# A change to a kernel

A Trainium2 kernel in raw Bass. Each change is traced through the code before it is run; then its result is given, and at the end why.

## The inputs

The reference program's inputs, by name, type and shape:

~~~text
L0_attn_x: float32 [1, 2048, 256]
L0_attn_q_a_w: float32 [682, 256]
L0_attn_q_a_ln: float32 [682]
L0_attn_q_b_w: float32 [2048, 682]
L0_attn_kv_a_w: float32 [96, 256]
L0_attn_kv_a_ln: float32 [32]
L0_attn_kv_b_w: float32 [3072, 32]
L0_attn_o_w: float32 [256, 2048]
L0_ffn_gate_w: float32 [256, 32]
L0_ffn_w_gate: float32 [32, 256, 176]
L0_ffn_w_up: float32 [32, 256, 176]
L0_ffn_w_down: float32 [32, 176, 256]
L0_ffn_sw_gate: float32 [256, 352]
L0_ffn_sw_up: float32 [256, 352]
L0_ffn_sw_down: float32 [352, 256]
L0_c: float32 [1, 256]
L0_wmod: float32 [256, 1536]
~~~

## The kernel

This version passes the check below. Parts that the changes do not touch are left out, as marked.

~~~python
from contextlib import ExitStack
import numpy as np
import concourse.bass as bass
from concourse import mybir
F32 = mybir.dt.float32
F32R = mybir.dt.float32r
I32 = mybir.dt.int32
U32 = mybir.dt.uint32
ALU = mybir.AluOpType
ACT = mybir.ActivationFunctionType
AX = mybir.AxisListType
ds = bass.ds
P = 128
S = 2048
D = 256
T = S // P
DK = D // P
H = 16
ROPE = 64
HALF = ROPE // 2
C = 32
QK = 128
V = 128
KA = ROPE + C
KS = KA + 1
QR = 682
RT = -(-QR // P)
RL = QR - (RT - 1) * P
HC = H * C
QC = 512
E = 32
TOPK = 6
GROUPS = 4
EPG = E // GROUPS
M = 176
MH = M // 2
SH = 2 * M
SLOT_TILES = S * TOPK // P + E
TILES = SLOT_TILES + 2 * T
STEPS_V = 4 * 4 + 2
SCALE = float(1.0 / np.sqrt(np.float32(QK)))
STEPS = 32
CP = 64
class Chain:
    def __init__(self, engine, semaphore):
        self.engine, self.semaphore, self.before, self.now = engine, semaphore, 0, 0
    def __call__(self, instruction):
        instruction.then_inc(self.semaphore, 1)
        self.now += 1
        self.engine.wait_ge(self.semaphore, self.before + self.now)
    def enter(self, i, each):
        self.start, self.each = self.before + self.now, each
        self.before, self.now = self.start + i * each, 0
    def leave(self, end, unit=1):
        assert self.now == self.each * unit, (self.now, self.each, unit)
        self.before, self.now = self.start + end * self.each, 0
def program(nc, a, out):
    top = ExitStack()
    with top:
        def sb(stack, name, cols, dt=F32, parts=P):
            return stack.enter_context(nc.sbuf_tensor(name, [parts, cols], dt))
# ... lines 62 to 67 left out
        slots_dram = nc.dram_tensor("expert_rows", [SLOT_TILES * P + S, D], F32, kind="Internal").ap()
        done_dram = nc.dram_tensor("expert_out", [TILES * P, D], F32, kind="Internal").ap()
# ... lines 70 to 81 left out
def mods_and_weights(nc, a, x, ident, ones, mod, wov, hT, weff, caug, cosq, sinq, k_hi, k_lo, slots_dram, cbar):
    st = ExitStack()
    with st:
        def sb(name, cols, dt=F32):
            return st.enter_context(nc.sbuf_tensor(name, [P, cols], dt))
        def pb(name, banks=1):
            return st.enter_context(nc.psum_tensor(name, [P, 512 * banks], F32))
        def sem(name):
            return st.enter_context(nc.semaphore(name))
# ... lines 91 to 162 left out
        NLW = 9
        @block.sync
        def _(sp):
            sp.sem_inc(a_mm, 2)
            sp.dma_start(x[:, :].rearrange("p (t d) -> p t d", t=T),
                         a["x"].rearrange("(t p) d -> p t d", p=P)).then_inc(ld_x, 16)
            sp.dma_start(ccol[:, 0:DK], a["c"]).then_inc(ld_mod, 16)
            sp.dma_start(wmod.rearrange("p (k n) -> p k n", k=DK),
                         a["wmod"].rearrange("(k p) n -> p k n", p=P)).then_inc(ld_mod, 16)
            sp.dma_start(wqaT[:, :].rearrange("p (k n) -> p k n", k=DK),
                         a["wqaT"].rearrange("(k p) n -> p k n", p=P)).then_inc(ld_w, 16)
            sp.dma_start(wkvT[:, :].rearrange("p (k n) -> p k n", k=DK),
                         a["wkvT"].rearrange("(k p) n -> p k n", p=P)).then_inc(ld_w, 16)
            sp.dma_start(lnkv[:, :], a["lnkv"]).then_inc(ld_w, 16)
            sp.dma_start(cosq[0:ROPE, :], a["cos"]).then_inc(ld_w, 16)
            sp.dma_start(sinq[0:ROPE, :], a["sin"]).then_inc(ld_w, 16)
            sp.dma_start(wqa[:, 0:(RT - 1) * D].rearrange("p (k n) -> p k n", n=D),
                         a["wqa"][0:(RT - 1) * P, :].rearrange("(k p) n -> p k n", p=P)).then_inc(ld_w, 16)
            sp.dma_start(wqa[0:RL, (RT - 1) * D:RT * D], a["wqa"][(RT - 1) * P:QR, :]).then_inc(ld_w, 16)
            sp.dma_start(lnq[:, :], a["lnq"]).then_inc(ld_w, 16)
            sp.dma_start(woT, a["woT"]).then_inc(ld_w, 16)
            sp.dma_start(wv, a["wv"]).then_inc(fold_ready, 16)
            sp.wait_ge(consts, 4)
            sp.dma_start(fold[ROPE:P, :].rearrange("p (h n) -> p h n", h=H)[:, :, ROPE:KA],
                         a["wk"].rearrange("p (h n) -> p h n", h=H)).then_inc(fold_ready, 16)
            with sp.Fori(0, H // 2) as trip_no:
                h = trip_no * 2
                for u in range(2):
                    sp.wait_ge(a_mm, h + u + 1)
                    sp.dma_start(wqb[:, u * QR:(u + 1) * QR],
                                 a["wqb"][:, ds((h + u) * QR, QR)]).then_inc(ld_qb[u], 16)
        @block.gpsimd
        def _(gp):
            step = Chain(gp, pool)
            step(gp.memset(ident[:, :], 0.0))
            step(gp.affine_select(out=ident[:, :], in_=ident[:, :], compare_op=ALU.not_equal, fill=1.0,
                                  base=0, pattern=[[-1, P]], channel_multiplier=1))
            step(gp.memset(ones[:, :], 1.0))
            step(gp.memset(zeros, 0.0))
            step(gp.memset(k_hi[KA:KS, :].bitcast(F32), 1.0))
            step(gp.memset(k_lo[KA:KS, :].bitcast(F32), 0.0))
            step(gp.memset(fold[:, :], 0.0))
            step(gp.memset(caug[:, :], 0.0))
            step(gp.memset(caug[:, :].rearrange("p (t n) -> p t n", t=T)[:, :, C:C + 1], 1.0))
            step(gp.tensor_copy(fold[0:ROPE, :].rearrange("p (h n) -> p h n", h=H)[:, :, 0:ROPE],
                                ident[0:ROPE, 0:ROPE].rearrange("p (h n) -> p h n", h=1).to_broadcast([ROPE, H, ROPE])))
            gp.sem_inc(consts, 4)
            rows = slots_dram.rearrange("(n p r) d -> n p (r d)", p=P, r=2)
            with gp.Fori(0, SLOT_TILES // 2) as n:
                gp.dma_start(rows[ds(n, 1), :, :].rearrange("a p n -> (a p) n"), zeros).then_inc(zeroed, 16)
            gp.wait_ge(zeroed, 16 * (SLOT_TILES // 2))
        @block.scalar
        def _(act):
            act.wait_ge(ld_mod, 32)
            act.activation(ccol[:, DK:2 * DK], ccol[:, 0:DK], ACT.Exp, scale=-1.0).then_inc(exp_c, 1)
            act.wait_ge(var_ready, 1)
            act.activation(rstd[:, :], tmp16[:, 0:T], ACT.Sqrt).then_inc(rstd_ready, 1)
            with act.Fori(0, T // 2) as trip_no:
                t = trip_no * 2
                for u in range(2):
                    act.wait_ge(ht_mm, t + u + 3)
                    act.wait_ge(kv_mm, t + u + 1)
                    act.copy(hTb[:, u * D:(u + 1) * D], pt[u][:, 0:D]).then_inc(ht_ready, 1)
                    act.copy(hT[:, :].rearrange("p (k s) -> p k s", k=DK)[:, :, ds((t + u) * P, P)],
                             pt[u][:, 0:D].rearrange("p (k s) -> p k s", k=DK)).then_inc(ht_ready, 1)
                    act.wait_ge(kv_mm, t + u + 3)
                    for c in range(2):
                        act.activation(pw[u][:, c * 512:c * 512 + 341], pw[u][:, c * 512:c * 512 + 341], ACT.Square,
                                       accum_out=ssq[:, ds((t + u) * 3 + c, 1)])
                    act.wait_ge(kv_ready, t + u + 3)
                    act.activation(junk[:, ds((t + u) * C, C)], ckv[:, ds((t + u) * KA + ROPE, C)], ACT.Square,
                                   accum_out=ssq[:, ds((t + u) * 3 + 2, 1)]).then_inc(squares_ready, 1)
            act.wait_ge(sums_ready, 2)
            act.activation(rq[:, :], tmp16[:, 0:T], ACT.Sqrt).then_inc(roots_ready, 1)
            act.activation(rc[:, :], tmp16[:, T:2 * T], ACT.Sqrt).then_inc(roots_ready, 1)
        @block.vector
        def _(v):
# ... lines 240 to 255 left out
            var = mv[:, :].rearrange("p (t n) -> p t n", n=2)[:, :, 1]
            v.tensor_scalar(tmp16[:, 0:T], var, 1e-5, None, ALU.add).then_inc(var_ready, 1)
            for c in range(3):
                v.wait_ge(mod_mm, c + 1)
# ... lines 260 to 273 left out
            with v.Fori(0, T // 2) as trip_no:
                t = trip_no * 2
                step.enter(t, 2)
                for u in range(2):
# ... lines 278 to 281 left out
                    step(v.tensor_tensor(hb, hb, mod[:, D:2 * D], ALU.mult))
                    v.tensor_tensor(hb, hb, mod[:, 0:D], ALU.add).then_inc(h_ready, 1)
                for u in range(2):
                    v.wait_ge(kv_mm, t + u + 3)
# ... lines 286 to 289 left out
            step(v.tensor_tensor(tmp16[:, 0:T], s3[:, :, 0], s3[:, :, 1], ALU.add))
            v.tensor_scalar(tmp16[:, 0:T], tmp16[:, 0:T], 1.0 / QR, 1e-6, ALU.mult, ALU.add).then_inc(sums_ready, 1)
            v.tensor_scalar(tmp16[:, T:2 * T], s3[:, :, 2], 1.0 / C, 1e-6, ALU.mult, ALU.add).then_inc(sums_ready, 1)
            v.wait_ge(roots_ready, 2)
            step(v.reciprocal(rq[:, :], rq[:, :]))
# ... lines 295 to 440 left out
def attention(nc, hT, weff, caug, cosq, sinq, k_hi, k_lo, ident, cbar):
    st = ExitStack()
    with st:
        def sb(name, cols, dt=F32):
            return st.enter_context(nc.sbuf_tensor(name, [P, cols], dt))
        def pb(name, cols=QC):
            return st.enter_context(nc.psum_tensor(name, [P, cols], F32))
        def sem(name):
            return st.enter_context(nc.semaphore(name))
# ... lines 450 to 475 left out
        vec = sem("vec")
        def beside(first, last):
            at = {s: [] for s in range(STEPS)}
            if not first:
                at[0].append(("copy", 1))
                at[1].append(("turn", 1))
            at[16].append(("copy", 0))
            at[17].append(("turn", 0))
            if not last:
                for c in range(4):
                    at[2 + c].append(("project", c))
                    at[28 + c].append(("row", c))
                for n in range(4 * T):
                    at[6 + (n * 21) // (4 * T)].append(("max", n))
            return at
        ALONE = [("project", c) for c in range(4)] + [("max", n) for n in range(4 * T)] + [("row", c) for c in range(4)]
        def x_use(h, what, last=False):
            kind, c = what
            if h is None:
                return {"project": 0, "row": 4}[kind] + c
            if last:
                return 10 * h + {1: 7, 0: 8}[c]
            return 10 * h + {"turn": {1: 7, 0: 12}.get(c), "project": 8 + c, "row": 13 + c}[kind]
        block = st.enter_context(nc.Block())
        @block.gpsimd
        def _(gp):
            for u in range(2):
                gp.memset(q_lo[u][KA:KS, :].bitcast(F32), 0.0).then_inc(zero_rows, 1)
                gp.wait_ge(zero_rows, u + 1)
            w3 = weff[:, :].rearrange("p (k n) -> p k n", k=DK)
            with gp.Fori(0, H // 2) as trip_no:
                h = trip_no * 2
                for u in range(2):
                    gp.wait_ge(q_ready, 4 * (h + u) + 1)
                    gp.tensor_copy(wq[u][:, :].rearrange("p (k n) -> p k n", k=DK),
                                   w3[:, :, ds((h + u) * KA, KA)]).then_inc(wq_ready, 1)
        @block.scalar
        def _(act):
            with act.Fori(0, H) as h:
                for s in range(STEPS):
                    n = h * STEPS + s
                    act.wait_ge(s_mm, n + 1)
                    act.wait_ge(o_mm, n + 1)
                    act.activation(prob[s % 4][:, :], p_s[s % 2][:, :], ACT.Exp, scale=SCALE).then_inc(p_ready, 1)
        @block.vector
        def _(v):
            step = Chain(v, vec)
            def project(c, g, u, use):
                tok = slice(c * QC, (c + 1) * QC)
                v.wait_ge(x_mm, use + 1)
                v.wait_ge(q_ready, 4 * g + c + 5)
                step(v.tensor_tensor(q_raw[0:KA, :], p_x[0:KA, :], cosq[0:KA, tok], ALU.mult))
                step(v.tensor_tensor(rot[HALF:ROPE, :], p_x[0:HALF, :], sinq[0:HALF, tok], ALU.mult))
                v.tensor_tensor(rot[0:HALF, :], p_x[HALF:ROPE, :], sinq[HALF:ROPE, tok], ALU.mult).then_inc(x_used, 1)
                v.wait_ge(x_used, use + 2)
                step(v.tensor_tensor(q_raw[0:ROPE, :], q_raw[0:ROPE, :], rot[0:ROPE, :], ALU.add))
                step(v.tensor_copy(q_hi[u][0:KA, tok], q_raw[0:KA, :]))
                v.tensor_tensor(q_lo[u][0:KA, tok], q_raw[0:KA, :], q_hi[u][0:KA, tok].bitcast(F32),
                                ALU.subtract).then_inc(q_ready, 1)
            def maximum(n, g):
                v.wait_ge(max_mm, 64 * g + n + 1)
                v.tensor_reduce(maxes[:, n:n + 1], p_m[n % 2][:, :], AX.X, ALU.max).then_inc(max_used, 1)
                if n == 4 * T - 1:
                    v.wait_ge(max_used, 64 * g + n + 3)
                    v.tensor_reduce(maxneg[:, :], maxes[:, :].rearrange("p (t c) -> p t c", c=4), AX.X, ALU.max,
                                    negate=True).then_inc(neg_ready, 1)
                    v.wait_ge(neg_ready, g + 1)
            def row(c, u, use):
                v.wait_ge(x_mm, use + 1)
                v.tensor_copy(q_hi[u][KA:KS, c * QC:(c + 1) * QC], p_x[KA:KS, :]).then_inc(x_used, 1)
            def copy_out(half, h):
                v.wait_ge(o_mm, STEPS * h + 16 * half + 16 + 4)
                v.tensor_copy(att_t[:, :], p_o[:, :]).then_inc(o_copied, 1)
            def turn(half, h, use):
                v.wait_ge(x_mm, use + 1)
                src = p_x[:, :].rearrange("p (b s n) -> p b s n", b=4, s=2)
                r = recip[:, :].rearrange("p (b s n) -> p b s n", b=4, s=2)
                step(v.reciprocal(r, src[:, :, :, C:C + 1]))
                dst = cbar[:, half * 8 * HC:(half + 1) * 8 * HC].rearrange("p (s b n) -> p b s n", s=2, b=4)
                v.tensor_tensor(dst[:, :, :, ds(h * C, C)], src[:, :, :, 0:C], r.to_broadcast([P, 4, 2, C]),
                                ALU.mult).then_inc(x_used, 1)
                v.wait_ge(x_used, use + 2)
            def head(h, u, first=False, last=False):
                for s, todo in beside(first, last).items():
                    for what in todo:
                        kind, c = what
                        if kind == "project":
                            project(c, h + 1, 1 - u, x_use(h, what))
                        elif kind == "max":
                            maximum(c, h + 1)
                        elif kind == "row":
                            row(c, 1 - u, x_use(h, what))
                        elif kind == "copy":
                            copy_out(c, h - c)
                        else:
                            turn(c, h - c, x_use(h, what, last))
# ... lines 572 to 591 left out
        def _(pe):
            for s, n in ((x_used, 1), (q_ready, 5), (max_used, 2), (p_ready, 2), (o_mm, 4), (o_copied, 1)):
                pe.sem_inc(s, n)
            def project(c, g, u, use):
                pe.wait_ge(wq_ready, g + 1)
                pe.wait_ge(x_used, use + 1)
                for k in range(DK):
                    last = pe.matmul(p_x[0:KA, :], wq[u][:, k * KA:(k + 1) * KA],
                                     hT[:, k * S + c * QC:k * S + (c + 1) * QC], start=(k == 0), stop=(k == DK - 1))
                last.then_inc(x_mm, 1)
            def maximum(n, g, u):
                j, kc = n // 4, n % 4
                if kc == 0:
                    pe.wait_ge(q_ready, 4 * g + j // 4 + 6)
                pe.wait_ge(max_used, 64 * g + n + 1)
                pe.matmul(p_m[n % 2][:, :], q_hi[u][0:KA, j * P:(j + 1) * P], k_hi[0:KA, kc * QC:(kc + 1) * QC],
                          start=True, stop=True).then_inc(max_mm, 1)
            def row(c, g, use):
                pe.wait_ge(neg_ready, g + 1)
                pe.wait_ge(x_used, use + 1)
                for j in range(4):
                    last = pe.matmul(p_x[KA:KS, j * P:(j + 1) * P], maxneg[:, 4 * c + j:4 * c + j + 1], ident[:, :],
                                     start=True, stop=True)
                last.then_inc(x_mm, 1)
            def turn(half, h, use):
                pe.wait_ge(o_copied, 2 * h + half + 2)
                pe.wait_ge(x_used, use + 1)
                for b in range(4):
                    last = pe.transpose(p_x[:, b * P:(b + 1) * P], att_t[:, b * P:(b + 1) * P], ident[:, :])
                last.then_inc(x_mm, 1)
            def scores(s, h, u, rows_from):
                half, kt = s // 16, s % 16
                n = STEPS * h + s
                if kt == 0:
                    pe.wait_ge(x_used, rows_from + 2 * half + 3)
                pe.wait_ge(p_ready, n + 1)
                keys = slice(kt * P, (kt + 1) * P)
                for part, (kk, qq) in enumerate(((k_hi, q_hi), (k_hi, q_lo), (k_lo, q_hi))):
                    for j in range(2):
                        c = 2 * half + j
                        last = pe.matmul(p_s[s % 2][:, j * QC:(j + 1) * QC], kk[0:KS, keys],
                                         qq[u][0:KS, c * QC:(c + 1) * QC], start=(part == 0), stop=(part == 2))
                last.then_inc(s_mm, 1)
            def weigh(s, h):
                half, kt = s // 16, s % 16
                n = STEPS * h + s
                pe.wait_ge(p_ready, n + 3)
                if kt == 0:
                    pe.wait_ge(o_copied, 2 * h + half + 1)
                for j in range(2):
                    last = pe.matmul(p_o[j * CP:(j + 1) * CP, :], caug[:, kt * CP:(kt + 1) * CP],
                                     prob[s % 4][:, j * QC:(j + 1) * QC], start=(kt == 0), stop=(kt == 15))
                last.then_inc(o_mm, 1)
            def head(h, u, rows_from, first=False, last=False):
                for s, todo in beside(first, last).items():
                    scores(s, h, u, rows_from)
                    if s:
                        weigh(s - 1, h)
                    elif not first:
                        weigh(STEPS - 1, h - 1)
                    for what in todo:
                        kind, c = what
                        if kind == "project":
                            project(c, h + 1, 1 - u, x_use(h, what))
                        elif kind == "max":
                            maximum(c, h + 1, 1 - u)
                        elif kind == "row":
                            row(c, h + 1, x_use(h, what))
                        elif kind == "turn":
                            turn(c, h - c, x_use(h, what, last))
            pe.wait_ge(zero_rows, 2)
            for kind, c in ALONE:
                if kind == "project":
                    project(c, 0, 0, x_use(None, (kind, c)))
                elif kind == "max":
                    maximum(c, 0, 0)
# ... lines 668 to 677 left out
def ffn(nc, a, x, ident, mod, wov, cbar, slots_dram, done_dram, out):
    outer = ExitStack()
    with outer:
        def keep(name, cols, dt=F32):
            return outer.enter_context(nc.sbuf_tensor(name, [P, cols], dt))
# ... lines 683 to 693 left out
def project_out(nc, x, ident, mod, wov, cbar, mv, rstd):
    st = ExitStack()
    with st:
        def sb(name, cols, dt=F32):
            return st.enter_context(nc.sbuf_tensor(name, [P, cols], dt))
        def sem(name):
            return st.enter_context(nc.semaphore(name))
# ... lines 701 to 705 left out
        p_t = [st.enter_context(nc.psum_tensor(f"p_t{n}", [P, HC], F32)) for n in range(2)]
        p_y = [st.enter_context(nc.psum_tensor(f"p_y{n}", [P, D], F32)) for n in range(2)]
# ... lines 708 to 710 left out
        y_mm = sem("y_mm")
        y_used = sem("y_used")
        vec = sem("vec2")
# ... lines 714 to 718 left out
        def _(gp):
            with gp.Fori(0, T // 2) as trip_no:
                t = trip_no * 2
                for u in range(2):
                    gp.wait_ge(ct_mm, t + u + 1)
                    gp.tensor_copy(cst[u][:, :], cbar[:, ds((t + u) * HC, HC)]).then_inc(c_ready, 1)
        @block.scalar
        def _(act):
            with act.Fori(0, T // 2) as trip_no:
                t = trip_no * 2
                for u in range(2):
                    act.wait_ge(ct_mm, t + u + 3)
                    act.wait_ge(y_mm, t + u + 1)
                    act.copy(ctb[u][:, :], p_t[u][:, :]).then_inc(ct_ready, 1)
            act.wait_ge(var_ready, 1)
            act.activation(rstd[:, :], var[:, :], ACT.Sqrt).then_inc(root_ready, 1)
        @block.vector
        def _(v):
            step = Chain(v, vec)
            with v.Fori(0, T // 2) as trip_no:
                t = trip_no * 2
                step.enter(t, 1)
                for u in range(2):
                    xt = x[:, ds((t + u) * D, D)]
                    v.wait_ge(y_mm, t + u + 3)
                    v.tensor_tensor(gated[:, :], p_y[u][:, :], mod[:, 2 * D:3 * D], ALU.mult).then_inc(y_used, 1)
                    v.wait_ge(y_used, t + u + 3)
                    step(v.tensor_tensor(xt, xt, gated[:, :], ALU.add))
            step.leave(T, 2)
            with v.Fori(0, T) as t:
                v.bn_stats(stats[:, ds(t * 6, 6)], x[:, ds(t * D, D)]).then_inc(stats_ready, 1)
            v.wait_ge(stats_ready, T)
            for t in range(T):
                last = v.bn_aggr(mv[:, t * 2:(t + 1) * 2], stats[:, t * 6:(t + 1) * 6])
            step(last)
            v.tensor_scalar(var[:, :], mv[:, :].rearrange("p (t n) -> p t n", n=2)[:, :, 1], 1e-5, None,
                            ALU.add).then_inc(var_ready, 1)
            v.wait_ge(root_ready, 1)
            step(v.reciprocal(rstd[:, :], rstd[:, :]))
        @block.tensor
        def _(pe):
            for s in (ct_mm, ct_ready, y_mm, y_used):
                pe.sem_inc(s, 2)
            with pe.Fori(0, T // 2) as trip_no:
                t = trip_no * 2
                for u in range(2):
                    pe.wait_ge(c_ready, t + u + 1)
                    pe.wait_ge(ct_ready, t + u + 1)
                    for g in range(4):
                        last = pe.transpose(p_t[u][:, g * P:(g + 1) * P], cst[u][:, g * P:(g + 1) * P], ident[:, :])
                    last.then_inc(ct_mm, 1)
                    pe.wait_ge(ct_ready, t + u + 3)
                    pe.wait_ge(y_used, t + u + 1)
                    for g in range(4):
                        last = pe.matmul(p_y[u][:, :], ctb[u][:, g * P:(g + 1) * P], wov[:, g * D:(g + 1) * D],
                                         start=(g == 0), stop=(g == 3))
                    last.then_inc(y_mm, 1)
def route(nc, a, x, ident, mod, mv, rstd, hall, weight, slot, slot_out, tile_expert, slots_dram):
    st = ExitStack()
    with st:
        def sb(name, cols, dt=F32):
            return st.enter_context(nc.sbuf_tensor(name, [P, cols], dt))
        def sem(name):
            return st.enter_context(nc.semaphore(name))
        PADG = 16
        PADE = E + 8
# ... lines 785 to 806 left out
        before = sb("before", (T + 1) * E)
# ... lines 808 to 815 left out
        p_t = [st.enter_context(nc.psum_tensor(f"p_tn{n}", [P, D], F32)) for n in range(2)]
        p_l = [st.enter_context(nc.psum_tensor(f"p_l{n}", [P, E], F32)) for n in range(2)]
        p_pos = st.enter_context(nc.psum_tensor("p_pos", [P, T * E], F32))
        p_cnt = st.enter_context(nc.psum_tensor("p_cnt", [P, E], F32))
# ... lines 820 to 826 left out
        exped = sem("exped3")
# ... lines 828 to 832 left out
        vec = sem("vec3")
# ... lines 834 to 836 left out
        def _(sp):
            for k in range(DK):
                sp.dma_start(gate[:, k * E:(k + 1) * E], a["gate"][k * P:(k + 1) * P, :]).then_inc(ld, 16)
            sp.dma_start(lower[:, :], a["lower"]).then_inc(ld, 16)
            sp.dma_start(thresholds[:, :], a["thresholds"]).then_inc(ld, 16)
            sp.dma_start(numbers[:, :], a["numbers"]).then_inc(ld, 16)
            sp.wait_ge(kept, T + 2)
            sp.dma_start(slots_dram[SLOT_TILES * P:SLOT_TILES * P + S, :].rearrange("(t p) d -> p t d", p=P),
                         hall[:, :].rearrange("p (t d) -> p t d", t=T)).then_inc(stored, 16)
            sp.wait_ge(stored, 16)
        @block.gpsimd
        def _(gp):
            step = Chain(gp, pool)
            step(gp.memset(ones[:, :], 1.0))
            step(gp.memset(gpad[:, :].rearrange("p (t n) -> p t n", t=T)[:, :, GROUPS:8], -1.0))
            step(gp.memset(gpad[:, :].rearrange("p (t n) -> p t n", t=T)[:, :, 8:PADG], 2.0))
            step(gp.memset(gkey[:, :], 2.0))
            step(gp.memset(ekey[:, :], 2.0))
            step(gp.memset(tsum[:, 0:T], float(E)))
            step(gp.memset(tsum[:, T:2 * T], float(E + 1)))
            step(gp.memset(before[:, 0:E], 0.0))
            gp.memset(epad[:, :].rearrange("p (t n) -> p t n", t=T)[:, :, E:PADE], 2.0).then_inc(pads, 1)
            gp.wait_ge(pads, 1)
            with gp.Fori(0, T // 2) as trip_no:
                t = trip_no * 2
                for u in range(2):
                    gp.wait_ge(h_ready, t + u + 1)
                    gp.tensor_copy(hall[:, ds((t + u) * D, D)], hb[u][:, :]).then_inc(kept, 1)
        @block.scalar
        def _(act):
            with act.Fori(0, T // 2) as trip_no:
                t = trip_no * 2
                for u in range(2):
                    act.wait_ge(t_mm, t + u + 3)
                    act.wait_ge(l_mm, t + u + 1)
                    act.copy(h2T[u][:, :], p_t[u][:, :]).then_inc(t_ready, 1)
                    act.wait_ge(l_mm, t + u + 3)
                    act.activation(sc[:, ds((t + u) * E, E)], p_l[u][:, :], ACT.Exp, scale=-1.0).then_inc(l_used, 1)
        @block.vector
        def _(v):
            step = Chain(v, vec)
            def t3(tensor, n=E):
                return tensor[:, :].rearrange("p (t n) -> p t n", n=n)
            with v.Fori(0, T // 2) as trip_no:
                t = trip_no * 2
                step.enter(t, 2)
                for u in range(2):
# ... lines 884 to 887 left out
                    step(v.tensor_tensor(hb[u][:, :], hb[u][:, :], mod[:, 4 * D:5 * D], ALU.mult))
                    v.tensor_tensor(hb[u][:, :], hb[u][:, :], mod[:, 3 * D:4 * D], ALU.add).then_inc(h_ready, 1)
            step.leave(T, 2)
            v.wait_ge(l_used, T + 2)
# ... lines 892 to 919 left out
            step(last)
            v.tensor_scalar(t3(chosen), t3(erep, PADE)[:, :, 0:E], -5.0, None, ALU.is_equal).then_inc(chosen_ready, 1)
            v.wait_ge(chosen_ready, 1)
            with v.Fori(0, T) as t:
# ... lines 924 to 926 left out
            step.leave(T)
            v.tensor_copy(first[:, :], before[:, T * E:(T + 1) * E]).then_inc(cum_ready, 1)
            step(v.tensor_tensor(wn[:, :], sc[:, :], chosen[:, :], ALU.mult))
            step(v.tensor_reduce(wsum[:, :], t3(wn), AX.X, ALU.add))
# ... lines 931 to 970 left out
        def _(pe):
            for s in (t_mm, t_ready, l_mm, l_used, kept):
                pe.sem_inc(s, 2)
            pe.wait_ge(ld, 16 * (DK + 3))
            with pe.Fori(0, T // 2) as trip_no:
                t = trip_no * 2
                for u in range(2):
                    pe.wait_ge(h_ready, t + u + 1)
                    pe.wait_ge(t_ready, t + u + 1)
                    for k in range(DK):
                        last = pe.transpose(p_t[u][:, k * P:(k + 1) * P], hb[u][:, k * P:(k + 1) * P], ident[:, :])
                    last.then_inc(t_mm, 1)
                    pe.wait_ge(t_ready, t + u + 3)
                    pe.wait_ge(l_used, t + u + 1)
                    for k in range(DK):
                        last = pe.matmul(p_l[u][:, :], h2T[u][:, k * P:(k + 1) * P], gate[:, k * E:(k + 1) * E],
                                         start=(k == 0), stop=(k == DK - 1))
                    last.then_inc(l_mm, 1)
            pe.wait_ge(pads, 1)
            pe.wait_ge(chosen_ready, 1)
            pe.matmul(p_pos[:, :], lower[:, :], chosen[:, :], start=True, stop=False)
            pe.wait_ge(cum_ready, 1)
            pe.matmul(p_pos[:, :], ones[:, :], before[:, 0:T * E], start=False, stop=True).then_inc(pos_mm, 1)
            pe.matmul(p_cnt[:, :], ones[:, :], before[:, T * E:(T + 1) * E], start=True, stop=True).then_inc(pos_mm, 1)
def experts(nc, a, ident, hall, slot, tile_expert, slots_dram, done_dram):
    st = ExitStack()
    with st:
        def sb(name, cols, dt=F32, parts=P):
            return st.enter_context(nc.sbuf_tensor(name, [parts, cols], dt))
        def pb(name):
            return st.enter_context(nc.psum_tensor(name, [P, 512], F32))
        def sem(name):
            return st.enter_context(nc.semaphore(name))
        U = 4
        rows = [sb(f"rows{n}", D) for n in range(U)]
        w_in = [sb(f"w_in{n}", DK * 2 * M) for n in range(U)]
        w_out = [sb(f"w_out{n}", 2 * D, parts=MH) for n in range(U)]
        rT = [sb("rT0", D), sb("rT1", D)]
        ex = [sb("ex0", M), sb("ex1", M)]
        hid = [sb("hid0", M), sb("hid1", M)]
        hidT = [sb("hidT0", 2 * P, parts=MH), sb("hidT1", 2 * P, parts=MH)]
        y = [sb("y0", D), sb("y1", D)]
        stage = [sb("stage0", D), sb("stage1", D)]
        stage_slot = [sb("stage_slot0", 8, U32), sb("stage_slot1", 8, U32)]
        p_r = pb("p_r")
        p_g = [pb(f"p_g{n}") for n in range(U)]
        p_h = pb("p_h")
        p_y = [pb("p_d0"), pb("p_d1")]
        staged = sem("staged")
        issued = sem("issued")
        scattered = [sem("scattered0"), sem("scattered1")]
        row_ld = [sem(f"row_ld{n}") for n in range(U)]
        w_ld = [sem(f"w_ld{n}") for n in range(U)]
        r_mm = sem("r_mm")
        r_used = sem("r_used")
        g_mm = sem("g_mm")
        exped = sem("exped4")
        hid_ready = sem("hid_ready")
        h_mm = sem("h_mm")
        h_used = sem("h_used")
        y_mm = sem("y_mm4")
        y_ready = sem("y_ready")
        y_out = [sem("y_out0"), sem("y_out1")]
        vec = sem("vec4")
        block = st.enter_context(nc.Block())
        CREDIT = {r_mm: U, r_used: 1, g_mm: 2, exped: 0, hid_ready: U, h_mm: 2, h_used: 1, y_mm: U, y_ready: 2}
        w_in_dram = a["w_in"]
        w_out_dram = a["w_out"]
        @block.gpsimd
        def _(gp):
            gp.sem_inc(staged, 1)
            def scatter(t, u):
                gp.tensor_copy(stage[u][:, :], hall[:, ds((t + u) * D, D)])
                gp.tensor_copy(stage_slot[u][:, 0:TOPK], slot[:, ds((t + u) * 8, TOPK)]).then_inc(staged, 1)
                gp.wait_ge(staged, t + u + 2)
                gp.sem_inc(issued, 1)
                for j in range(TOPK):
                    gp.indirect_dma_start(
                        out=slots_dram[0:SLOT_TILES * P, :],
                        out_offset=bass.IndirectOffsetOnAxis(ap=stage_slot[u][:, j:j + 1], axis=0),
                        in_=stage[u][:, :], in_offset=None).then_inc(scattered[u], 16)
            for u in range(2):
                scatter(0, u)
            with gp.Fori(0, T // 2 - 1) as trip_no:
                t = 2 + trip_no * 2
                for u in range(2):
                    gp.wait_ge(scattered[u], 8 * TOPK * t)
                    scatter(t, u)
        @block.sync
        def _(sp):
            for s, n in CREDIT.items():
                if n:
                    sp.sem_inc(s, n)
            def load(i, u, row):
                e = sp.value_load(tile_expert[0:1, ds(i + u, 1)], min_val=0, max_val=E + 1)
                sp.wait_ge(r_mm, i + u + 1)
                sp.dma_start(rows[u][:, :], slots_dram[ds(row, P), :]).then_inc(row_ld[u], 16)
                sp.wait_ge(y_mm, i + u + 1)
                sp.dma_start(w_in[u][:, :].rearrange("p (k n) -> p k n", k=DK),
                             w_in_dram[ds(e, 1), :, :].rearrange("a (k p) n -> p (a k) n", p=P)).then_inc(w_ld[u], 16)
                sp.dma_start(w_out[u][:, :].rearrange("p (k n) -> p k n", k=2),
                             w_out_dram[ds(e, 1), :, :].rearrange("a (k p) n -> p (a k) n", p=MH)).then_inc(w_ld[u], 16)
            with sp.Fori(0, T // U) as trip_no:
                i = trip_no * U
                for u in range(U):
                    load(i, u, (i + u + SLOT_TILES) * P)
            with sp.Fori(0, T // U) as trip_no:
                i = T + trip_no * U
                for u in range(U):
                    load(i, u, (i + u + SLOT_TILES - T) * P)
            for s in scattered:
                sp.wait_ge(s, 16 * TOPK * T // 2)
            with sp.Fori(0, (TILES - 2 * T) // U) as trip_no:
                i = 2 * T + trip_no * U
                for u in range(U):
                    load(i, u, (i + u - 2 * T) * P)
        def tile_of(i, u):
            return i + u
        @block.scalar
        def _(act):
            def copy_rows(n, u):
                act.wait_ge(r_mm, n + U + 1)
                act.wait_ge(g_mm, n + 1)
                act.copy(rT[u % 2][:, :], p_r[:, 0:D]).then_inc(r_used, 1)
            def exp_gate(n, u):
                act.wait_ge(g_mm, n + 3)
                act.wait_ge(hid_ready, n + U - 1)
                act.activation(ex[u % 2][:, :], p_g[u % U][:, 0:M], ACT.Exp, scale=-1.0).then_inc(exped, 1)
            def copy_hidden(n, u):
                act.wait_ge(h_mm, n + 3)
                act.wait_ge(y_mm, n + U - 1)
                act.copy(hidT[u % 2][:, :], p_h[0:MH, 0:2 * P]).then_inc(h_used, 1)
            def store(n, u):
                act.wait_ge(y_ready, n + 3)
                act.dma_start(done_dram[ds(n * P, P), :], y[u % 2][:, :]).then_inc(y_out[u % 2], 16)
            def trip(i, u, ahead=2):
                n = i + u
                copy_hidden(n, u)
                if ahead == 2:
                    copy_rows(n + 2, u + 2)
                    exp_gate(n + 2, u + 2)
                store(n, u)
            for n in range(2):
                copy_rows(n, n)
                exp_gate(n, n)
            with act.Fori(0, (TILES - U) // U) as trip_no:
                i = trip_no * U
                for u in range(U):
                    trip(i, u)
            for u in range(U):
                trip(TILES - U, u, 2 if u < U - 2 else 0)
            for s in y_out:
                act.wait_ge(s, 16 * TILES // 2 + 16)
        @block.vector
        def _(v):
            step = Chain(v, vec)
            def silu(n, u):
                g, up = p_g[u % U][:, 0:M], p_g[u % U][:, M:2 * M]
                v.wait_ge(exped, n + 1)
                v.wait_ge(h_mm, n + 1)
                e = ex[u % 2][:, :]
                step(v.tensor_scalar(e, e, 1.0, None, ALU.add))
                step(v.reciprocal(e, e))
                step(v.tensor_tensor(e, e, g, ALU.mult))
                v.tensor_tensor(hid[u % 2][:, :], e, up, ALU.mult).then_inc(hid_ready, 1)
            def copy_y(n, u):
                v.wait_ge(y_mm, n + U + 1)
                v.wait_ge(y_out[u % 2], 8 * (n - u % 2) + 16)
                v.tensor_copy(y[u % 2][:, :], p_y[u % 2][:, 0:D]).then_inc(y_ready, 1)
            for s in y_out:
                v.sem_inc(s, 16)
            for n in range(2):
                silu(n, n)
            start = step.now
            with v.Fori(0, (TILES - U) // U) as trip_no:
                i = trip_no * U
                step.before, step.now = start + i * 3, 0
                for u in range(U):
                    silu(i + u + 2, u + 2)
                    copy_y(i + u, u)
            step.before, step.now = start + (TILES - U) * 3, 0
            for u in range(U):
                if u < U - 2:
                    silu(TILES - U + u + 2, u + 2)
                copy_y(TILES - U + u, u)
        @block.tensor
        def _(pe):
            def turn_rows(n, u, ring):
                pe.wait_ge(row_ld[u % U], ring)
                pe.wait_ge(r_used, n + 1)
                for k in range(DK):
                    last = pe.transpose(p_r[:, k * P:(k + 1) * P], rows[u % U][:, k * P:(k + 1) * P], ident[:, :])
                last.then_inc(r_mm, 1)
            def gate_up(n, u, ring):
                pe.wait_ge(r_used, n + 2)
                pe.wait_ge(w_ld[u % U], 2 * ring)
                pe.wait_ge(hid_ready, n + 1)
                for k in range(DK):
                    last = pe.matmul(p_g[u % U][:, 0:2 * M], rT[u % 2][:, k * P:(k + 1) * P],
                                     w_in[u % U][:, k * 2 * M:(k + 1) * 2 * M], start=(k == 0), stop=(k == DK - 1))
                last.then_inc(g_mm, 1)
            def turn_hidden(n, u):
                pe.wait_ge(hid_ready, n + U + 1)
                pe.wait_ge(h_used, n + 1)
                for k in range(2):
                    last = pe.transpose(p_h[0:MH, k * P:(k + 1) * P], hid[u % 2][:, k * MH:(k + 1) * MH], ident[:, :])
                last.then_inc(h_mm, 1)
            def down(n, u):
                pe.wait_ge(h_used, n + 2)
                pe.wait_ge(y_ready, n + 1)
                for k in range(2):
                    last = pe.matmul(p_y[u % 2][:, 0:D], hidT[u % 2][:, k * P:(k + 1) * P],
                                     w_out[u % U][:, k * D:(k + 1) * D], start=(k == 0), stop=(k == 1))
                last.then_inc(y_mm, 1)
            def trip(i, u, ring, ahead=2):
                n = i + u
                turn_hidden(n, u)
                if ahead == 2:
                    late = ring + (16 if u + 2 >= U else 0)
                    turn_rows(n + 2, u + 2, late)
                    gate_up(n + 2, u + 2, late)
                down(n, u)
            for n in range(2):
                turn_rows(n, n, 16)
                gate_up(n, n, 16)
            with pe.Fori(0, (TILES - U) // U) as trip_no:
                i = trip_no * U
                for u in range(U):
                    trip(i, u, i * (16 // U) + 16)
            for u in range(U):
                trip(TILES - U, u, 16 * (TILES // U), 2 if u < U - 2 else 0)
def combine(nc, x, mod, weight, slot_out, done_dram, out):
    st = ExitStack()
    with st:
        def sb(name, cols, dt=F32):
            return st.enter_context(nc.sbuf_tensor(name, [P, cols], dt))
        def sem(name):
            return st.enter_context(nc.semaphore(name))
        PARTS = TOPK + 2
# ... lines 1210 to 1219 left out
        vec = sem("vec5")
        block = st.enter_context(nc.Block())
        @block.gpsimd
        def _(gp):
            with gp.Fori(0, T // 2) as trip_no:
                t = trip_no * 2
                for u in range(2):
                    gp.wait_ge(used, t + u + 1)
                    gp.tensor_copy(slot_now[u][:, 0:TOPK], slot_out[:, ds((t + u) * 8, TOPK)]).then_inc(slot_ready, 1)
                    gp.wait_ge(slot_ready, t + u + 1)
                    gp.sem_inc(issued, 1)
                    for j in range(TOPK):
                        gp.indirect_dma_start(
                            out=got[u][:, j * D:(j + 1) * D], out_offset=None,
                            in_=done_dram,
                            in_offset=bass.IndirectOffsetOnAxis(ap=slot_now[u][:, j:j + 1], axis=0)
                        ).then_inc(gathered[u], 16)
        @block.sync
        def _(sp):
            sp.sem_inc(used, 2)
            for s in written:
                sp.sem_inc(s, 16)
            with sp.Fori(0, T // 2) as trip_no:
                t = trip_no * 2
                for u in range(2):
                    sp.wait_ge(used, t + u + 1)
                    for part in range(2):
                        sp.dma_start(got[u][:, (TOPK + part) * D:(TOPK + part + 1) * D],
                                     done_dram[ds((t + u + T * part) * P, P), :]).then_inc(shared[u], 16)
        @block.scalar
        def _(act):
            with act.Fori(0, T // 2) as trip_no:
                t = trip_no * 2
                for u in range(2):
                    act.wait_ge(done, t + u + 1)
                    act.dma_start(out[ds((t + u) * P, P), :], acc[u][:, :]).then_inc(written[u], 16)
            for s in written:
                act.wait_ge(s, 16 * T // 2 + 16)
        @block.vector
        def _(v):
            step = Chain(v, vec)
            with v.Fori(0, T // 2) as trip_no:
                t = trip_no * 2
                step.enter(t, TOPK + 1)
                for u in range(2):
                    g = got[u]
                    v.wait_ge(shared[u], 16 * t + 32)
                    v.wait_ge(gathered[u], 16 * TOPK // 2 * t + 16 * TOPK)
                    v.wait_ge(written[u], 8 * t + 16)
                    step(v.tensor_tensor(acc[u][:, :], g[:, TOPK * D:(TOPK + 1) * D], g[:, (TOPK + 1) * D:PARTS * D],
                                         ALU.add))
                    for j in range(TOPK):
                        ins = v.scalar_tensor_tensor(out=acc[u][:, :], in0=g[:, j * D:(j + 1) * D],
                                                     scalar=weight[:, ds((t + u) * 8 + j, 1)], in1=acc[u][:, :],
                                                     op0=ALU.mult, op1=ALU.add)
                        if j < TOPK - 1:
                            step(ins)
                        else:
                            ins.then_inc(used, 1)
                            v.wait_ge(used, t + u + 3)
                    step(v.tensor_tensor(acc[u][:, :], acc[u][:, :], mod[:, 5 * D:6 * D], ALU.mult))
                    v.tensor_tensor(acc[u][:, :], acc[u][:, :], x[:, ds((t + u) * D, D)], ALU.add).then_inc(done, 1)
            step.leave(T, 2)
def kernel(**inputs):
# ... lines 1284 to 1326 left out
    for name, array in arrays.items():
        array = np.ascontiguousarray(array)
        feed[f"in_{name}"] = array
        aps[name] = nc.dram_tensor(f"in_{name}", array.shape, mybir.dt.from_np(array.dtype), kind="ExternalInput").ap()
    out = nc.dram_tensor("out", [S, D], F32, kind="ExternalOutput").ap()
# ... lines 1332 to 1335 left out
~~~

## The check

Each version is built for the chip and then run in the instruction-level simulator with its race detector on. The run must end, and the outputs must be finite and agree with the reference within bounds. A version can fail by a data race, a semaphore race, a deadlock, NaN or inf, wrong values, a read of memory that it has not written, or a refusal by the build. The simulator fills memory that was never written with NaN and refuses most reads of bytes that still belong to an earlier tile.

## Change 1, to the kernel above

~~~diff
--- before.py
+++ after.py
@@ -486,7 +486,12 @@
                     at[2 + c].append(("project", c))
                     at[28 + c].append(("row", c))
                 for n in range(4 * T):
-                    at[6 + (n * 21) // (4 * T)].append(("max", n))
+                    at[6 + (n * 22) // (4 * T)].append(("max", n))
+            for s, todo in at.items():
+                maxima = [what for what in todo if what[0] == "max"]
+                copies = [what for what in todo if what[0] == "copy"]
+                others = [what for what in todo if what[0] not in ("max", "copy")]
+                at[s] = maxima[:2] + copies + maxima[2:] + others
             return at
         ALONE = [("project", c) for c in range(4)] + [("max", n) for n in range(4 * T)] + [("row", c) for c in range(4)]
         def x_use(h, what, last=False):
@@ -511,6 +516,7 @@
                                    w3[:, :, ds((h + u) * KA, KA)]).then_inc(wq_ready, 1)
         @block.scalar
         def _(act):
+            act.preload_act_table(ACT.Exp)
             with act.Fori(0, H) as h:
                 for s in range(STEPS):
                     n = h * STEPS + s
@@ -619,7 +625,7 @@
                 for b in range(4):
                     last = pe.transpose(p_x[:, b * P:(b + 1) * P], att_t[:, b * P:(b + 1) * P], ident[:, :])
                 last.then_inc(x_mm, 1)
-            def scores(s, h, u, rows_from):
+            def scores(s, h, u, rows_from, between):
                 half, kt = s // 16, s % 16
                 n = STEPS * h + s
                 if kt == 0:
@@ -627,6 +633,8 @@
                 pe.wait_ge(p_ready, n + 1)
                 keys = slice(kt * P, (kt + 1) * P)
                 for part, (kk, qq) in enumerate(((k_hi, q_hi), (k_hi, q_lo), (k_lo, q_hi))):
+                    if part and between:
+                        between.pop(0)()
                     for j in range(2):
                         c = 2 * half + j
                         last = pe.matmul(p_s[s % 2][:, j * QC:(j + 1) * QC], kk[0:KS, keys],
@@ -644,17 +652,18 @@
                 last.then_inc(o_mm, 1)
             def head(h, u, rows_from, first=False, last=False):
                 for s, todo in beside(first, last).items():
-                    scores(s, h, u, rows_from)
+                    maxima = [(lambda c=c: maximum(c, h + 1, 1 - u)) for kind, c in todo if kind == "max"]
+                    scores(s, h, u, rows_from, maxima)
                     if s:
                         weigh(s - 1, h)
                     elif not first:
                         weigh(STEPS - 1, h - 1)
+                    for m in maxima:
+                        m()
                     for what in todo:
                         kind, c = what
                         if kind == "project":
                             project(c, h + 1, 1 - u, x_use(h, what))
-                        elif kind == "max":
-                            maximum(c, h + 1, 1 - u)
                         elif kind == "row":
                             row(c, h + 1, x_use(h, what))
                         elif kind == "turn":
@@ -1009,7 +1018,7 @@
         ex = [sb("ex0", M), sb("ex1", M)]
         hid = [sb("hid0", M), sb("hid1", M)]
         hidT = [sb("hidT0", 2 * P, parts=MH), sb("hidT1", 2 * P, parts=MH)]
-        y = [sb("y0", D), sb("y1", D)]
+        y = [sb(f"y{n}", D) for n in range(U)]
         stage = [sb("stage0", D), sb("stage1", D)]
         stage_slot = [sb("stage_slot0", 8, U32), sb("stage_slot1", 8, U32)]
         p_r = pb("p_r")
@@ -1024,16 +1033,15 @@
         r_mm = sem("r_mm")
         r_used = sem("r_used")
         g_mm = sem("g_mm")
-        exped = sem("exped4")
+        silued = sem("silued")
         hid_ready = sem("hid_ready")
         h_mm = sem("h_mm")
         h_used = sem("h_used")
         y_mm = sem("y_mm4")
         y_ready = sem("y_ready")
-        y_out = [sem("y_out0"), sem("y_out1")]
-        vec = sem("vec4")
+        y_out = [sem(f"y_out{n}") for n in range(U)]
         block = st.enter_context(nc.Block())
-        CREDIT = {r_mm: U, r_used: 1, g_mm: 2, exped: 0, hid_ready: U, h_mm: 2, h_used: 1, y_mm: U, y_ready: 2}
+        CREDIT = {r_mm: U, r_used: 1, g_mm: 2, silued: 0, hid_ready: U, h_mm: 2, h_used: 1, y_mm: U, y_ready: 2}
         w_in_dram = a["w_in"]
         w_out_dram = a["w_out"]
         @block.gpsimd
@@ -1070,85 +1078,82 @@
                              w_in_dram[ds(e, 1), :, :].rearrange("a (k p) n -> p (a k) n", p=P)).then_inc(w_ld[u], 16)
                 sp.dma_start(w_out[u][:, :].rearrange("p (k n) -> p k n", k=2),
                              w_out_dram[ds(e, 1), :, :].rearrange("a (k p) n -> p (a k) n", p=MH)).then_inc(w_ld[u], 16)
-            with sp.Fori(0, T // U) as trip_no:
+            def store(n, u):
+                sp.wait_ge(y_ready, n + 3)
+                sp.dma_start(done_dram[ds(n * P, P), :], y[u][:, :]).then_inc(y_out[u], 16)
+            for u in range(U):
+                load(0, u, (u + SLOT_TILES) * P)
+            with sp.Fori(1, T // U) as trip_no:
                 i = trip_no * U
                 for u in range(U):
                     load(i, u, (i + u + SLOT_TILES) * P)
+                    store(i + u - U, u)
             with sp.Fori(0, T // U) as trip_no:
                 i = T + trip_no * U
                 for u in range(U):
                     load(i, u, (i + u + SLOT_TILES - T) * P)
+                    store(i + u - U, u)
             for s in scattered:
                 sp.wait_ge(s, 16 * TOPK * T // 2)
             with sp.Fori(0, (TILES - 2 * T) // U) as trip_no:
                 i = 2 * T + trip_no * U
                 for u in range(U):
                     load(i, u, (i + u - 2 * T) * P)
-        def tile_of(i, u):
-            return i + u
+                    store(i + u - U, u)
+            for u in range(U):
+                store(TILES - U + u, u)
+            for s in y_out:
+                sp.wait_ge(s, 16 * TILES // U + 16)
         @block.scalar
         def _(act):
             def copy_rows(n, u):
                 act.wait_ge(r_mm, n + U + 1)
                 act.wait_ge(g_mm, n + 1)
                 act.copy(rT[u % 2][:, :], p_r[:, 0:D]).then_inc(r_used, 1)
-            def exp_gate(n, u):
+            def silu_gate(n, u):
                 act.wait_ge(g_mm, n + 3)
                 act.wait_ge(hid_ready, n + U - 1)
-                act.activation(ex[u % 2][:, :], p_g[u % U][:, 0:M], ACT.Exp, scale=-1.0).then_inc(exped, 1)
+                act.activation(ex[u % 2][:, :], p_g[u % U][:, 0:M], ACT.Silu).then_inc(silued, 1)
             def copy_hidden(n, u):
                 act.wait_ge(h_mm, n + 3)
                 act.wait_ge(y_mm, n + U - 1)
                 act.copy(hidT[u % 2][:, :], p_h[0:MH, 0:2 * P]).then_inc(h_used, 1)
-            def store(n, u):
-                act.wait_ge(y_ready, n + 3)
-                act.dma_start(done_dram[ds(n * P, P), :], y[u % 2][:, :]).then_inc(y_out[u % 2], 16)
             def trip(i, u, ahead=2):
                 n = i + u
                 copy_hidden(n, u)
                 if ahead == 2:
                     copy_rows(n + 2, u + 2)
-                    exp_gate(n + 2, u + 2)
-                store(n, u)
+                    silu_gate(n + 2, u + 2)
+            act.preload_act_table(ACT.Silu)
             for n in range(2):
                 copy_rows(n, n)
-                exp_gate(n, n)
+                silu_gate(n, n)
             with act.Fori(0, (TILES - U) // U) as trip_no:
                 i = trip_no * U
                 for u in range(U):
                     trip(i, u)
             for u in range(U):
                 trip(TILES - U, u, 2 if u < U - 2 else 0)
-            for s in y_out:
-                act.wait_ge(s, 16 * TILES // 2 + 16)
         @block.vector
         def _(v):
-            step = Chain(v, vec)
             def silu(n, u):
-                g, up = p_g[u % U][:, 0:M], p_g[u % U][:, M:2 * M]
-                v.wait_ge(exped, n + 1)
+                up = p_g[u % U][:, M:2 * M]
+                v.wait_ge(silued, n + 1)
                 v.wait_ge(h_mm, n + 1)
-                e = ex[u % 2][:, :]
-                step(v.tensor_scalar(e, e, 1.0, None, ALU.add))
-                step(v.reciprocal(e, e))
-                step(v.tensor_tensor(e, e, g, ALU.mult))
-                v.tensor_tensor(hid[u % 2][:, :], e, up, ALU.mult).then_inc(hid_ready, 1)
+                v.tensor_tensor(hid[u % 2][:, :], ex[u % 2][:, :], up, ALU.mult).then_inc(hid_ready, 1)
             def copy_y(n, u):
                 v.wait_ge(y_mm, n + U + 1)
-                v.wait_ge(y_out[u % 2], 8 * (n - u % 2) + 16)
-                v.tensor_copy(y[u % 2][:, :], p_y[u % 2][:, 0:D]).then_inc(y_ready, 1)
+                v.wait_ge(y_out[u], (n - u) * (16 // U) + 16)
+                v.tensor_copy(y[u][:, :], p_y[u % 2][:, 0:D]).then_inc(y_ready, 1)
             for s in y_out:
                 v.sem_inc(s, 16)
             for n in range(2):
                 silu(n, n)
-            start = step.now
             with v.Fori(0, (TILES - U) // U) as trip_no:
                 i = trip_no * U
-                step.before, step.now = start + i * 3, 0
                 for u in range(U):
                     silu(i + u + 2, u + 2)
                     copy_y(i + u, u)
-            step.before, step.now = start + (TILES - U) * 3, 0
             for u in range(U):
                 if u < U - 2:
                     silu(TILES - U + u + 2, u + 2)
~~~

### Trace

1. The hunks, in order.
   - `beside`: the spread of maxima goes from `*21` to `*22`, and each step's list is reordered to two maxima, copies, remaining maxima, others.
   - Attention scalar: `preload_act_table(ACT.Exp)`.
   - PE `scores`: pops maxima between parts. `head` runs the leftovers after `weigh`. Touches `p_m`, `max_mm`, `max_used`.
   - Experts allocation: four `y`, four `y_out`, `silued` replaces `exped`, `vec4` is gone.
   - SP: first four loads peeled, `store` moved here.
   - Scalar: Silu replaces Exp, stores are gone.
   - Vector: silu becomes one multiply; `copy_y` uses `y[u]`.

2. Maximum placement. n=0 gives s=6 and n=63 gives 6+1386//64=27. The rows start at 28, so `neg_ready` is still produced before `row` on both engines. Projects at 2 to 5 precede s=6. Each step carries two or three maxima. Reassigning existing keys while iterating `at.items()` does not change the dictionary's size.

3. Do PE and vector meet maxima in the same order against `copy` and `turn`? At s=16, n*22//64=10 gives n=30, 31. PE runs score part 0, max 30, part 1, max 31, part 2, `weigh(15)`. Vector runs max 30, max 31, then `copy_out(0)`, which waits `o_mm >= 32h+20`: credit 4 plus 32h+16 weighs, exactly `weigh(15)`. Had there been a third maximum, both sides would place it after that point. At s=17 the maxima are n=32, 33, 34 and `turn` is last on both engines; `weigh(16)` waits `o_copied >= 2h+2`, met by credit 1 plus 2h+1 copies. That copy sits in vector's step 16, and its producer `weigh(15)` is already issued. No cycle there.

4. Could a maximum inside `scores` stall on work that needs this score? Max n waits `max_used >= 64g+n+1`; with credit 2 that is maximum n-2 consumed. For n=34 this is max 32, which vector reads before `turn(0)`. For n=35 at s=18 it is max 33, also before that turn. For n=0, g=1 it needs 65, and 64+2 is available. The kc==0 wait for n=0 is `q_ready >= 4g+6`, reached by project 0 (5+4g+1), issued at s=2. Vector's step 5 projection waits only on PE's step 5 matmuls. Nothing waits forward.

5. Interleaving accumulation groups: parts 0 to 2 accumulate in `p_s[s%2]`, while a maximum writes `p_m[n%2]` with `start=True`. The Trainium skill's PSUM page limits the clearing to the bank written. The two are separate PSUM tensors, the maximum fills a full 512-column bank, and each scores matmul fills 512 fp32 columns, so the partial sum stays intact. Vector reads `p_m[n%2]` after `max_mm`, and PE rewrites it only after `max_used` for n-2. The lambda binds `c=c`, while `h` and `u` stay fixed for that call; `pop(0)` shrinks the same list that the later loop uses, so no maximum is issued twice.

6. The q buffers: do moved maxima read `q_hi[1-u]` outside its life? The earliest is still s=6, after projection, and the latest is s=27. The next overwrite follows an `x_mm` wait on a later PE matmul, and the matmuls complete in program order. Row KA is outside `q_hi[u][0:KA]`. Closed. The calls to `head` are left out; its signature is unchanged.

7. Silu handoff. `silu_gate(n)` waits `g_mm >= n+3`, which is credit 2 plus gates 0..n, and `hid_ready >= n+3`, which with credit 4 is n-1 multiplies. So multiply n-2, the last reader of `ex[n%2]`, has finished. For n=0 the wait is 3 against 4. Vector waits `silued >= n+1`, with no credit on `silued`. Its multiply has one SBUF input and one PSUM input, legal under the one-PSUM-input limit, and both start at partition 0.

8. Can ACT and vector now read one `p_g` bank together? Vector reads bank n%4 only after Silu n completed; ACT's next read is bank (n+1)%4. ACT cannot reach n+4 before gate n+4, which waits `hid_ready >= n+5`, i.e. multiply n. PE's overwrite closes by the same line. The deleted chain ordered `e` in place; that buffer is now written only by ACT. `hid[n%2]` is guarded by `h_mm >= n+1`, i.e. turn n-2 done.

9. Silu values: x·sigmoid(x) equals the old g/(1+exp(-g)). Silu is a listed function, and the preload names it before any use. ACT's copies sit beside it; the skill says copy is in every set.

10. Stores. SP loops: peeled loads 0..3; trips 1..3 load 4..15 and store 0..11; the next loop loads 16..31 and stores 12..27; the last loads 32..159 and stores 28..155; the tail stores 156..159. Every tile is loaded and stored once, with slot u equal to n%4 throughout. TILES is 96+32+32=160. `store(n)` waits `y_ready >= n+3`, credit 2 plus copies 0..n.

11. `y[u]` reuse: `copy_y` waits `y_out[u] >= (n-u)*4+16`. n=0: 16, the credit. n=4: 32, store 0 landed. n=156+u: 640, 39 stores plus credit. The final SP wait is 16*160//4+16=656, forty stores plus credit. Only one store per semaphore is in flight, since the next needs a copy that waits for the full count. The skill's warning about shared DMA semaphores is met.

12. Does merging stores into SP's queue deadlock? Load n waits `y_mm >= n+1`, i.e. down n-4. That trip needs rows and weights n-2, issued earlier, and copy n-6 through `y_ready`, which needs store n-10, issued right after load n-6. Then store n-4 needs copy n-4, which needs down n-4 and store n-8, issued. Check n=8: down 4 needs load 6 and copy 2; store 4 needs store 0, issued after load 4. Tail: store 156 needs copy 156, which needs down 156, load 158 and store 152, all issued. The scattered wait before load 32 depends only on gpsimd's scatters, which need `staged`, credited by gpsimd, and `hall`.

13. ACT losing its store wait: `copy_rows(n+2)` still waits `g_mm` for gate n, and `copy_hidden(n)` waits `y_mm` for down n-2. Neither `rT` nor `hidT` relied on `y_ready`. `combine` reads `done_dram` in a later block, after SP's final waits.

14. Resources: semaphores change by minus two plus three minus one, net zero (`exped`/`silued` swap aside, `vec4` gone, two `y_out` added gives plus one). That parenthesis corrects the count to plus one: removed `exped4`, `vec4`; added `silued` and two `y_out`. SBUF grows by 2 KiB per partition, with no new PSUM. SP has four more `value_load` calls; the printed code does not show a register limit.

15. No step found a fault. The riskiest new access is SP's store of `y[u]` against vector's rewrite, closed by `v.wait_ge(y_out[u], (n - u) * (16 // U) + 16)`; next is the maximum order around `copy_out`, closed by step 3. Remaining doubt lies in builder support for the preload and Silu. The forecast is a pass.

Verdict before the run: it passes the check (chance of passing: 85 in 100).

### Result

The version passed the check.

## Why change 1 passed

A near version deadlocked:

~~~text
DeadlockException: Deadlock detected!
simulate(): machine quiescent with 9 timeline(s) still parked — deadlock:
  Core 0: DVE waits for PE, PE waits for DVE.
  The program has branches, so an instruction said to be still to come may never run.
  Core 0: DVE is stuck at I-1544 (Reciprocal, kernel.py:554): x_mm (Sem139) is 12 and must be >= 13. PE I-2981 (Matmult, kernel.py:621) would add 1, but comes 5 instructions after I-2975, where PE is stuck; 27 more instructions would add to it.
[cut]
~~~

From that version to this one:

~~~diff
--- before.py
+++ after.py
@@ -488,4 +488,9 @@
                 for n in range(4 * T):
                     at[6 + (n * 22) // (4 * T)].append(("max", n))
+            for s, todo in at.items():
+                maxima = [what for what in todo if what[0] == "max"]
+                copies = [what for what in todo if what[0] == "copy"]
+                others = [what for what in todo if what[0] not in ("max", "copy")]
+                at[s] = maxima[:2] + copies + maxima[2:] + others
             return at
         ALONE = [("project", c) for c in range(4)] + [("max", n) for n in range(4 * T)] + [("row", c) for c in range(4)]
@@ -1014,5 +1019,5 @@
         hid = [sb("hid0", M), sb("hid1", M)]
         hidT = [sb("hidT0", 2 * P, parts=MH), sb("hidT1", 2 * P, parts=MH)]
-        y = [sb("y0", D), sb("y1", D)]
+        y = [sb(f"y{n}", D) for n in range(U)]
         stage = [sb("stage0", D), sb("stage1", D)]
         stage_slot = [sb("stage_slot0", 8, U32), sb("stage_slot1", 8, U32)]
@@ -1035,5 +1040,5 @@
         y_mm = sem("y_mm4")
         y_ready = sem("y_ready")
-        y_out = [sem("y_out0"), sem("y_out1")]
+        y_out = [sem(f"y_out{n}") for n in range(U)]
         block = st.enter_context(nc.Block())
         CREDIT = {r_mm: U, r_used: 1, g_mm: 2, silued: 0, hid_ready: U, h_mm: 2, h_used: 1, y_mm: U, y_ready: 2}
@@ -1076,5 +1081,5 @@
             def store(n, u):
                 sp.wait_ge(y_ready, n + 3)
-                sp.dma_start(done_dram[ds(n * P, P), :], y[u % 2][:, :]).then_inc(y_out[u % 2], 16)
+                sp.dma_start(done_dram[ds(n * P, P), :], y[u][:, :]).then_inc(y_out[u], 16)
             for u in range(U):
                 load(0, u, (u + SLOT_TILES) * P)
@@ -1099,5 +1104,5 @@
                 store(TILES - U + u, u)
             for s in y_out:
-                sp.wait_ge(s, 16 * TILES // 2 + 16)
+                sp.wait_ge(s, 16 * TILES // U + 16)
         @block.scalar
         def _(act):
@@ -1139,6 +1144,6 @@
             def copy_y(n, u):
                 v.wait_ge(y_mm, n + U + 1)
-                v.wait_ge(y_out[u % 2], 8 * (n - u % 2) + 16)
-                v.tensor_copy(y[u % 2][:, :], p_y[u % 2][:, 0:D]).then_inc(y_ready, 1)
+                v.wait_ge(y_out[u], (n - u) * (16 // U) + 16)
+                v.tensor_copy(y[u][:, :], p_y[u % 2][:, 0:D]).then_inc(y_ready, 1)
             for s in y_out:
                 v.sem_inc(s, 16)
~~~

The fragile place is step 17 of `head`. `n * 22 // 64` puts maxima 32, 33 and 34 there, beside `("turn", 0)`. PE now issues max 32 and 33 between score parts, then `weigh(16)`, max 34, and only then the turn. Max 34 waits `max_used >= 64 * g + 35`; with credit 2, vector must already have consumed max 32.

The added line `at[s] = maxima[:2] + copies + maxima[2:] + others` makes vector consume all three maxima before `turn`. Without it, `beside` lists the turn first. Vector then waits for PE's transposes, while PE waits at max 34 for vector's max 32.

The near run fits: eight ALONE uses plus four projections give `x_mm` 12, and the turn's use 12 requires 13. DVE is stuck at the Reciprocal of `turn`. The message does not print PE's wait; it is likely the `max_used` wait of max 34. The before kernel walked one list in one order on both engines.

Step 16 holds only maxima 30 and 31. Both precede `weigh(15)` on PE, and the two credits cover them. The deciding rule comes from the code: each engine's in-order waits must follow compatible orders. The four-deep `y` ring does not bear on this deadlock.

The trace in hindsight. The forecast was right. Steps 3 and 4 decided it: "`turn` is last on both engines" and "For n=34 this is max 32, which vector reads before `turn(0)`" are exactly what the near version lacked. Step 15 nevertheless ranked the `y[u]` rewrite first and the order around `copy_out` second; the near run broke at `turn`.

Step 14 is false in "net zero": `exped4` and `vec4` go, `silued` and two `y_out` come, so plus one, as that step then corrects.

Step 5's separate PSUM tensors and step 13's "later block" rest on left-out lines. The result settles, for the check only, the doubts about the preload, Silu and the extra `value_load` calls; the chip was not run.

To carry over. When one engine's work is hoisted out of a shared schedule, compare both engines' resulting orders at each step where a consumer also blocks on later producer work, counting how many items the buffer credits let the producer run ahead.
